# A change to a kernel

A Trainium2 kernel in raw Bass. Each change is traced through the code before it is run; then its result is given, and at the end why.

## The inputs

The reference program's inputs, by name, type and shape:

~~~text
x: float32 [4, 128, 512]
ctx_768: float32 [4, 2048, 384]
mask_BxS_bf1: bool [4, 128]
mask_BxS2_bf1: bool [4, 2048]
L0_xattn_Wq: float32 [512, 128]
L0_xattn_Wk: float32 [384, 128]
L0_xattn_Wv: float32 [384, 512]
L0_xattn_W_film_in: float32 [512, 1024]
L0_xattn_b_film_in: float32 [1024]
L0_xattn_W_film_out: float32 [512, 1024]
L0_xattn_b_film_out: float32 [1024]
L0_xattn_g_norm_in: float32 [512]
L0_xattn_b_norm_in: float32 [512]
L0_xattn_g_norm_out: float32 [512]
L0_xattn_b_norm_out: float32 [512]
L0_xattn_g_ffn: float32 [512]
L0_xattn_b_ffn: float32 [512]
L0_xattn_W1: float32 [512, 2048]
L0_xattn_b1: float32 [2048]
L0_xattn_W2: float32 [2048, 512]
L0_xattn_b2: float32 [512]
L0_xattn_log_dt: float32 [512]
L0_xattn_A_re: float32 [512, 64]
L0_xattn_A_im: float32 [512, 64]
L0_xattn_C_re: float32 [512, 64]
L0_xattn_C_im: float32 [512, 64]
L0_xattn_D_skip: float32 [512]
L0_xattn_mod_gate: float32 []
L0_attn_Wq: float32 [512, 512]
L0_attn_Wk: float32 [512, 512]
L0_attn_Wv: float32 [512, 512]
L0_attn_Wo: float32 [512, 512]
L0_ffn_gate_w: float32 [16, 512]
L0_ffn_w1: float32 [16, 512, 1024]
L0_ffn_w2: float32 [16, 1024, 512]
~~~

## The kernel

This version passes the check below. Parts that the changes do not touch are left out, as marked.

~~~python
import math
from contextlib import ExitStack
import numpy as np
import concourse.bass as bass
from concourse import mybir
P = 128
B, T, D = 4, 128, 512
G, DV = 2048, 384
XH, DH = 4, 32
TOPK = 32
NCH = 32
NST = 64
HID = 4 * D
NH = 16
E, F, CAP = 16, 1024, 80
KD = D // P
# ... lines 17 to 24 left out
ROUND = float(1.5 * 2 ** 23)
TWO_PI = 6.283185
NSLOT = E * CAP
NROW = NSLOT + 2 * B * T
NXC = NSLOT // P
NPAIR, ROWS, TAIL = E // 2, 64, CAP - 64
FIRST = 2 * CAP + TAIL
XCH = [1] + [min((2 * CAP * (m + 1) + TAIL - 1) // P + 1, NXC) for m in range(1, NPAIR)] + [NXC]
# ... lines 33 to 41 left out
for _n, _w in [("ident", P), ("diag", 4), ("off1", 1), ("sign", 1), ("mhalf", 4), ("sel", B), ("one", 1), ("slot", FIRST),
               ("expert", E), ("spare", 2 * B), ("fxa", P), ("fxb", P), ("fkp", P), ("fkb", P), ("ga", P), ("gb", P),
# ... lines 44 to 48 left out
def shape_constants():
# ... lines 50 to 72 left out
    put("tri", (q[:, None] < q[None, :]).astype(float))
    put("ones", 1.0)
    put("diag", (q[:, None] // LA % 4 == np.arange(4)[None, :]).astype(float))
    put("slot", np.arange(FIRST)[None, :])
    put("expert", np.arange(E)[None, :])
    top = (q < NST).astype(float)[:, None]
# ... lines 79 to 82 left out
    put("sel", (q[:, None] % B == np.arange(B)[None, :]).astype(float))
    put("spare", NSLOT + P * np.arange(2 * B)[None, :] + q[:, None])
# ... lines 85 to 87 left out
def build(nc, I, out, xrows, yrows, kdram):
    fp32, bf16, u32, u8 = mybir.dt.float32, mybir.dt.bfloat16, mybir.dt.uint32, mybir.dt.uint8
    ALU, ACT, AX = mybir.AluOpType, mybir.ActivationFunctionType, mybir.AxisListType
    ctx = ExitStack()
    with ctx:
        def sb(name, shape, dt=fp32):
            return ctx.enter_context(nc.sbuf_tensor(name, shape, dt))
# ... lines 95 to 98 left out
        S_ = Sems()
        X = sb("X", [P, B, D])
        XT = sb("XT", [P, B, D])
        TT = sb("TT", [P, KD, D])
# ... lines 103 to 105 left out
        KP = sb("KP", [P, D])
# ... lines 107 to 121 left out
        EV = sb("EV", [P, TOPK])
        SM = sb("SM", [P, 4, 4])
        BN = sb("BN", [P, B, 6])
        MV = sb("MV", [P, B, 2])
        VE = sb("VE", [P, B])
        RS = sb("RS", [P, B])
        TM8 = sb("TM8", [P, B], u8)
        TM = sb("TM", [P, B])
        MG = sb("MG", [P, 1])
        DSK = sb("DSK", [P, KD])
        B1 = sb("B1", [P, HID // P])
        GFF = sb("GFF", [P, KD])
        BFF = sb("BFF", [P, KD])
        MV2 = sb("MV2", [P, B, 2])
        VE2 = sb("VE2", [P, B])
        RS2 = sb("RS2", [P, B])
        NB2 = sb("NB2", [P, B])
        PR = sb("PR", [P, B, E])
        V8 = sb("V8", [P, B, 8])
        I8 = sb("I8", [P, B, 8], u32)
        I8F = sb("I8F", [P, B, 2])
# ... lines 143 to 150 stand in the diff
        WT2 = sb("WT2", [P, B, 2])
        WS = sb("WS", [P, B, 4])
        EV3 = sb("EV3", [P, 1])
        GWT = sb("GWT", [P, KD, E])
        SCU = sb("SCU", [P, B, 2], u32)
        SC2 = sb("SC2", [P, B, 2])
        OKW = sb("OKW", [P, B, 2])
        LW = sb("LW", [P, B, 2])
        LS = sb("LS", [P, B, 2])
        IDB = sb("IDB", [P, P], bf16)
        CMB = sb("CMB", [P, P], bf16)
        WM = sb("WM", [P, 4, B])
        AR_W = 37888
        AR = sb("AR", [P, AR_W])
        def at(off, *shape):
            n = int(np.prod(shape))
            assert off + n <= AR_W
            v = AR[:, off:off + n]
            if len(shape) == 2:
                v = v.rearrange("p (a b) -> p a b", b=shape[1])
            elif len(shape) == 3:
# ... lines 172 to 177 left out
        W = [at(23552, G), X[:, :, :].rearrange("p b d -> p (b d)")]
        DS = TT[:, :, :].rearrange("p k d -> p (k d)")
# ... lines 180 to 182 left out
        SA = [at(31744 + 512 * n, D) for n in range(4)] + [CCT[:, n, :] for n in range(3)] \
            + [TT[:, n, :] for n in range(3)] + [at(31744 + 512 * n, D) for n in range(2)]
# ... lines 185 to 192 left out
        KTD, DTE, RDEN = KA, KA, KP
        CAND = [KA[:, n * 256:(n + 1) * 256].rearrange("p (a b) -> p a b", b=8) for n in range(2)]
        RD = KP[:, :].rearrange("p (a b) -> p a b", b=LB)
# ... lines 196 to 202 left out
        CTT, XL = at(15360, KD, B * T), at(17408, B, D)
        U, US = [at(35840 + 512 * n, D) for n in range(4)], at(35328, D)
        GEL = at(0, HID // P, B * T)
        VEC = {n: at(11264 + 512 * k, D) for k, n in enumerate(VECS)}
        W1 = at(21504, KD, HID)
        W2 = at(29696, HID // P, D)
        WTR = at(21504, 4, KD, D)
        QA, KS, VA = at(29696, KD, B * T), at(31744, KD, B * T), at(33792, B, D)
        PB = at(35840, 4, B * T)
        PBT = at(13824, 4, B * T)
        ARC, AO = at(9728, B * T), at(19456, KD, B * T)
        ZRO = at(5632, D)
        XG = at(15872, NXC, D)
        XET = at(8192, KD, NSLOT + TAIL)
        EW = [at(0, 2, KD * F), at(29696, 2, KD * F), at(21504, 2, KD * F)]
        EW1 = [w.rearrange("p a (k n) -> p a k n", k=KD) for w in EW]
        EW2 = [w.rearrange("p a (k n) -> p a k n", k=F // P) for w in EW]
        GA = at(15872, B, 2, D)
        H, HTL = CCT[:, 0:2, :].rearrange("p a b -> p (a b)"), CCT[:, 2, :]
        HT = TT[:, 0:2, :].rearrange("p a (b c) -> p (a b) c", c=P)
        HTT = TT[:, 2, :].rearrange("p (a b) -> p a b", b=P)
        YT = [TT[:, 3, 0:256], TT[:, 3, 256:512]]
        Y = [XT[:, 0, :], XT[:, 1, :]]
        OWM, OWT = XT[:, 2, :], [XT[:, 3, :], KA[:, :]]
        OHF = at(13824, B, FIRST)
        OHM = KP[:, :].rearrange("p (a b) -> p a b", b=P)
        OHT = [v[:, :].rearrange("p (a b) -> p a b", b=P) for v in (KB, QT)]
        def c(name, rows=P):
            o, w = CONST[name]
            return CST[0:rows, o:o + w]
        ident = c("ident")
        PS = ctx.enter_context(nc.psum_tensor("PS", [P, 8, 512], fp32))
        block = ctx.enter_context(nc.Block())
        class Chain:
            def __init__(self, eng, name):
                self.eng, self.sem, self.n = eng, S_[name], 0
            def __call__(self, ins):
                self.n += 1
                ins.then_inc(self.sem, 1)
                self.eng.wait_ge(self.sem, self.n)
        @block.sync
        def _(eng):
            def load(dst, src, sem):
                eng.dma_start(dst, src).then_inc(S_[sem], 16)
            ctxv = I["ctx"].rearrange("b (j p) d -> b p j d", p=P)
            cxtv = I["ctxT"].rearrange("b (j p) g -> b p j g", p=P)
            def load_ctxT(n):
                b, k = divmod(n, GC)
# ... lines 251 to 255 left out
            load(X[:, :, :], I["x"].rearrange("b t d -> t b d"), "ld_x")
# ... lines 257 to 261 left out
            load(MU8[:, :].rearrange("p g -> p g"),
                 I["mask_ctx"].unsqueeze(0).broadcast_to([P // B, B, G]), "ld_mask")
# ... lines 264 to 276 left out
            load(GWT[:, :, :], I["gate_w"].rearrange("(k p) e -> p k e", p=P), "ld_small")
# ... lines 278 to 280 left out
            eng.dma_start(xrows[0:NSLOT, :].rearrange("(c p) d -> p c d", p=P),
                          ZRO.unsqueeze(1).broadcast_to([P, NXC, D])).then_inc(S_["st_zero"], 16)
# ... lines 283 to 320 left out
            load(X[:, :, :], I["x"].rearrange("b t d -> t b d"), "ld_x")
# ... lines 322 to 329 left out
            for n, a in enumerate(("Aq", "Ak", "Av", "Ao")):
                load(WTR[:, n, :, :], I[a].rearrange("(k p) n -> p k n", p=P), f"ld_attn{n}")
# ... lines 332 to 341 left out
            eng.wait_ge(S_["av_ps"], 4)
            load_half(1)
            eng.wait_ge(S_["o_ps"], B)
            load_half(2)
            xgv = xrows[0:NSLOT, :].rearrange("(c p) d -> p c d", p=P)
            eng.wait_ge(S_["st_x"], 16 * 2 * B)
            eng.wait_ge(S_["first_ps"], 2)
            for h in range(NXC // 2):
                lo = max(2 * h, 1)
                load(XG[:, lo:2 * h + 2, :], xgv[:, lo:2 * h + 2, :], f"ld_xg{h}")
# ... lines 352 to 357 left out
            for b in range(B):
                eng.wait_ge(S_["fin"], b + 1)
                eng.dma_start(out[b], X[:, b, :]).then_inc(S_["st_out"], 16)
            eng.wait_ge(S_["st_out"], 16 * B)
        @block.gpsimd
        def _(eng):
            link = Chain(eng, "pool_chain")
            def rstd(n, lo=0, hi=B):
                eng.wait_ge(S_["var"], n)
                eng.tensor_tensor(RS[:, lo:hi], VE[:, lo:hi], c("mhalf")[:, lo:hi], ALU.pow).then_inc(S_["rstd"], 1)
            def add_head(i):
# ... lines 369 to 372 left out
                if h == 1:
# ... lines 374 to 377 left out
                    for half in (slice(0, G // 2), slice(G // 2, G)):
                        last = eng.tensor_tensor(DS[:, half], W[0][:, half], W[1][:, half], ALU.add)
                    last.then_inc(S_["added"], 1)
                else:
                    eng.wait_ge(S_["added"], sums_until(i) - 1)
                    for half in (slice(0, G // 2), slice(G // 2, G)):
                        last = eng.tensor_tensor(DS[:, half], DS[:, half], W[i % 2][:, half], ALU.add)
                    last.then_inc(S_["added"], 1)
            def fractions(q):
                eng.wait_ge(S_["whole"], q + 1)
                eng.tensor_tensor(ZA, ZA, MA, ALU.subtract).then_inc(S_["frac"], 1)
                for half in (slice(0, LB // 2), slice(LB // 2, LB)):
                    last = eng.tensor_tensor(ZT[:, half, :], ZT[:, half, :], MGN[:, half, :], ALU.subtract)
                last.then_inc(S_["frac"], 1)
            def magnitudes(q):
# ... lines 393 to 395 left out
                for lo, hi in ((0, NST), (NST, 0)):
                    eng.dma_start(PW[hi:hi + NST], PM[lo:lo + NST]).then_inc(S_["swap"], 16)
# ... lines 398 to 401 left out
            def powers(q):
                eng.wait_ge(S_["swap"], 32 * (q + 1))
                a1, a2 = (v[:, q * P:(q + 1) * P].unsqueeze(2).broadcast_to([P, P, LA]) for v in (A1, A2))
# ... lines 405 to 411 left out
            def ratios():
                are, aim, cr, ci = (ABC[:, n, :] for n in range(4))
                tt, ts = eng.tensor_tensor, eng.tensor_scalar
                mul, add, sub = ALU.mult, ALU.add, ALU.subtract
# ... lines 416 to 423 left out
                link(tt(SA[1], SA[1], cr, sub))
                link(tt(SA[1], SA[1], RDEN[:, :], mul))
            def coefficients():
                tt, ts = eng.tensor_tensor, eng.tensor_scalar
                mul, add, sub = ALU.mult, ALU.add, ALU.subtract
                eng.wait_ge(S_["s4"], 4)
                link(ts(SA[6], SA[5], 1.0, None, add))
                link(tt(SA[4], SA[6], SA[4], mul))
                link(tt(SA[2], SA[2], SA[2], mul))
                link(ts(SA[2], SA[2], -2.0, None, mul))
# ... lines 434 to 439 left out
                link(tt(SA[2], SA[2], SA[4], sub))
                link(ts(A1, SA[2], c("sign"), 1.0, mul, mul))
# ... lines 442 to 472 left out
            eng.wait_ge(S_["gate"], 4)
# ... lines 474 to 501 left out
        def _(eng):
            link = Chain(eng, "act_chain")
            def columns(b, bank, ps, done):
                eng.wait_ge(S_[ps], b + 1)
                eng.activation(TT[:, :, b * T:(b + 1) * T], PS[:, bank, :].rearrange("p (a b) -> p a b", b=T),
                               ACT.Copy).then_inc(S_[done], 1)
# ... lines 508 to 525 left out
            def exponentials(m):
# ... lines 527 to 532 left out
                for i, v, a in pair:
                    link(eng.activation(a[:, 2:3], a[:, 1:2], ACT.Ln, scale=float(XH)))
# ... lines 535 to 541 left out
            def attended_rows(b, part):
                for k in part:
# ... lines 544 to 554 left out
            def lag_turns(q):
# ... lines 556 to 558 left out
                for k in range(LA):
                    eng.activation(ZA[:, :, k], ut, ACT.Identity, bias=c("off1"), scale=float(LB * k))
            def step_turns(q):
                ut = UT[:, q * P:(q + 1) * P]
                for k in range(LB):
                    last = eng.activation(ZT[:, k, :], ut, ACT.Identity, bias=c("off1"), scale=float(k))
                last.then_inc(S_["turn"], 1)
            def powers(q):
# ... lines 567 to 570 left out
                eng.preload_act_table_set("natural_log_exp_and_others")
                for k in range(LA):
                    last = eng.activation(MA[:, :, k], al, ACT.Exp, scale=float(LB * k))
                last.then_inc(S_["trig"], 1)
                for k in range(LB):
                    last = eng.activation(MGN[:, k, :], al, ACT.Exp, scale=float(k))
                last.then_inc(S_["trig"], 1)
            def text_columns(b, bank):
                eng.wait_ge(S_["tr_ps"], b + 1)
                eng.activation(TT[:, :, b * T:(b + 1) * T], PS[:, bank, :].rearrange("p (a b) -> p a b", b=T),
# ... lines 581 to 605 left out
            eng.preload_act_table_set("natural_log_exp_and_others")
            for m in range(NPH + 1):
# ... lines 608 to 628 left out
                else:
                    for part in ((0, 1), (2, 3)):
                        if m + 1 < NPH:
                            scores(m + 1, part)
                        if m == 0 and part[0]:
                            exponentials(0)
                        if q + 1 < B:
                            context_keys(q + 1, part)
# ... lines 637 to 655 left out
            for v in (BFI, BFO):
                eng.activation(v[:, 0, :], v[:, 0, :], ACT.Identity, bias=c("one"), scale=MG[:, 0:1])\
                   .then_inc(S_["gate"], 1)
                eng.activation(v[:, 1, :], v[:, 1, :], ACT.Copy, scale=MG[:, 0:1]).then_inc(S_["gate"], 1)
# ... lines 660 to 667 left out
            for dst, bank in ((KA, 4), (KP, 5), (KB, 7)):
                eng.activation(dst[:, :], PS[:, bank, :], ACT.Copy).then_inc(S_["spec"], 1)
            def ffn_columns(b):
                eng.wait_ge(S_["th_ps"], b + 1)
                for k in range(KD):
                    last = eng.activation(TT[:, k, b * T:(b + 1) * T], PS[:, 5, k * P:(k + 1) * P], ACT.Identity,
# ... lines 674 to 682 left out
            for b in range(3):
                columns(b, 4 + b % 2, "ta_ps", "ta_sb")
# ... lines 685 to 689 left out
            def exponents(u):
                for j in range(4):
                    eng.wait_ge(S_["a_shift"], 4 * u + j + 1)
                    eng.activation(PB[:, j, :], PB[:, j, :], ACT.Exp, scale=SCALE).then_inc(S_["a_exp"], 1)
            def row_reciprocals(u):
                eng.wait_ge(S_["av_ps"], u + 1)
                if u:
                    eng.wait_ge(S_["ao_sb"], u)
                link(eng.activation(ARC, PS[:, 7, :], ACT.Ln))
                eng.activation(ARC, ARC, ACT.Exp, scale=-1.0).then_inc(S_["a_rec"], 1)
            def weights(u, part):
                for j in part:
                    eng.wait_ge(S_["pt_ps"], 4 * u + j + 1)
                    if u and j == 0:
                        eng.wait_ge(S_["av_ps"], u)
                    eng.activation(PBT[:, j, :], PS[:, 4 + j % 2, :], ACT.Copy).then_inc(S_["pt_sb"], 1)
            for n in range(3):
                projected(n)
            columns(3, 5, "ta_ps", "ta_sb")
            for n in range(3, 6):
                projected(n)
            eng.preload_act_table_set("natural_log_exp_and_others")
            exponents(0)
            projected(6)
            projected(7)
            for u in range(4):
                weights(u, (0, 1))
                if u:
                    row_reciprocals(u - 1)
                weights(u, (2, 3))
                if u + 1 < 4:
                    exponents(u + 1)
                if u + 2 < 4:
# ... lines 723 to 735 stand in the diff
                               .rearrange("p (a b) -> p a b", b=FIRST), ACT.Copy).then_inc(S_["first_sb"], 1)
            def pair_gelu(m):
                eng.wait_ge(S_["m1_ps"], m + 1)
                if m:
                    eng.wait_ge(S_["ht_ps"], 3 * m)
                eng.activation(H[:, 0:512], PS[:, 4, :], ACT.Gelu).then_inc(S_["h_sb"], 1)
                eng.activation(H[:, 512:1024], PS[:, 5, :], ACT.Gelu).then_inc(S_["h_sb"], 1)
                eng.activation(HTL, PS[:, 6, :], ACT.Gelu).then_inc(S_["h_sb"], 1)
            pair_gelu(0)
            for m in range(NPAIR):
                if m + 1 < NPAIR:
                    pair_gelu(m + 1)
                y, yt, st = Y[m % 2], YT[m % 2], f"st_y{m % 2}"
                eng.wait_ge(S_["m2_ps"], m + 1)
                if m >= 2:
                    eng.wait_ge(S_[st], 16 * 6 * (m // 2))
                eng.activation(y, PS[:, m % 2, :], ACT.Copy).then_inc(S_["y_sb"], 1)
                eng.activation(yt, PS[:, 2, 0:256], ACT.Copy).then_inc(S_["y_sb"], 1)
                if m + 1 < NPAIR:
                    eng.wait_ge(S_["y_sb"], 2 * (m + 1))
                    for x in range(2):
                        r = (2 * m + x) * CAP
                        eng.dma_start(yrows[r:r + ROWS, :], y[ROWS * x:ROWS * x + ROWS, :]).then_inc(S_[st], 16)
                        for n in range(2):
                            q = ROWS * x + 32 * n
                            eng.dma_start(yrows[r + ROWS:r + CAP, 256 * n:256 * n + 256], yt[q:q + TAIL, :])\
                               .then_inc(S_[st], 16)
        @block.vector
        def _(eng):
# ... lines 765 to 767 left out
            def stats(src, b):
                count[0] += 1
                link(eng.bn_stats(out=BN[:, b, :], in_=src[:, b, :]))
                link(eng.bn_aggr(out=MV[:, b, :], in_=BN[:, b, :]))
                eng.tensor_scalar(VE[:, b:b + 1], MV[:, b, 1:2], EPS, None, ALU.add).then_inc(S_["var"], 1)
                return count[0]
            def normal(src, b, n, gain=None, bias=None, done=None):
                eng.wait_ge(S_["rstd"], n)
                last = eng.tensor_scalar(XL[:, b, :], src[:, b, :], MV[:, b, 0:1], RS[:, b:b + 1],
                                         ALU.subtract, ALU.mult)
                if gain is not None:
                    link(last)
                    link(eng.tensor_tensor(XL[:, b, :], XL[:, b, :], gain, ALU.mult))
                    last = eng.tensor_tensor(XL[:, b, :], XL[:, b, :], bias, ALU.add)
                if done:
                    last.then_inc(S_[done], 1)
                else:
                    link(last)
            def exact(i):
# ... lines 787 to 793 left out
                exact_link(eng.tensor_scalar(XW, XW, TAKEN, None, ALU.is_equal))
# ... lines 795 to 819 left out
            def settle(m):
                for g in range(4):
                    last = eng.reduce_sum(FQ[:, g:g + 1], FL[32 * g:32 * g + 32, :], AX.X)
                link(last)
                link(eng.reduce_max(FT[:, 0:1], FQ[:, :], AX.X))
                link(eng.transpose(FTT[:, :], FT[:, :]))
                link(eng.reduce_max(FM[0:1, :], FTT[0:1, :], AX.X))
# ... lines 827 to 844 left out
            def diagonal(q):
                eng.wait_ge(S_["g_ps"], q + 1)
                m = c("diag").unsqueeze(1).broadcast_to([P, P, 4])
                link(eng.tensor_tensor(GD.rearrange("p (a b) -> p a b", b=4),
                                       PS[:, 7, :].rearrange("p (a b) -> p a b", b=4), m, ALU.mult))
                eng.reduce_sum(RD[:, GRPS * q:GRPS * (q + 1), :],
                               GD.rearrange("p (a b c) -> p a b c", b=LB, c=4), AX.X).then_inc(S_["diag"], 1)
            eng.wait_ge(S_["ld_x"], 16)
            first = stats(X, 0)
            count[0] += 1
            for b in range(1, B):
                link(eng.bn_stats(out=BN[:, b, :], in_=X[:, b, :]))
# ... lines 857 to 859 left out
            for b in range(B):
                eng.wait_ge(S_["rstd"], min(b, 1) + first)
                eng.tensor_scalar(XT[:, b, :], X[:, b, :], MV[:, b, 0:1], RS[:, b:b + 1],
# ... lines 863 to 873 left out
            tt, ts = eng.tensor_tensor, eng.tensor_scalar
            mul, add, sub = ALU.mult, ALU.add, ALU.subtract
            link(tt(UT, DTE[:, :], aim, mul))
            ts(UT, UT, 1.0 / (2 * math.pi), None, mul).then_inc(S_["ut"], 1)
            link(tt(AL, DTE[:, :], are, mul))
            eng.wait_ge(S_["ut"], 1)
            link(ts(SA[0], UT, 0.5, None, mul))
            link(ts(SA[1], SA[0], ROUND, -ROUND, add, add))
            link(tt(SA[2], SA[0], SA[1], sub))
            link(ts(SA[1], UT, ROUND, -ROUND, add, add))
            tt(SA[3], UT, SA[1], sub).then_inc(S_["phase"], 1)
# ... lines 885 to 887 left out
            link(ts(RDEN[:, :], RDEN[:, :], 0.5, None, mul))
# ... lines 889 to 909 left out
            def modulate(b):
                xl = XL[:, b, :]
# ... lines 912 to 914 left out
                link(tt(xl, xl, US, mul))
                link(tt(xl, PS[:, 1, :], xl, add))
                tt(xl, xl, BFI[:, 1, :], add).then_inc(S_["x2"], 1)
            def last_powers():
                eng.wait_ge(S_["swap"], 32 * 4)
                a1, a2 = (v[:, 3 * P:4 * P].unsqueeze(2).broadcast_to([P, P, LA]) for v in (A1, A2))
                link(tt(PM, PM, a1, mul))
                link(tt(PW, PW, a2, mul))
                tt(PM, PM, PW, sub).then_inc(S_["powers"], 1)
            last_powers()
            eng.wait_ge(S_["powers"], 4)
            eng.wait_ge(S_["gate"], 4)
# ... lines 927 to 931 left out
            for b in range(B):
# ... lines 933 to 935 left out
                link(tt(U[0], U[0], U[1], sub))
                link(tt(U[2], PS[:, 2, :], KB[:, :], mul))
                link(tt(U[3], PS[:, 3, :], KP[:, :], mul))
                tt(U[2], U[2], U[3], add).then_inc(S_["yf"], 1)
                if b:
                    normal(XT, b - 1, 3 + b, done="xl")
# ... lines 942 to 951 left out
                stats(XT, b)
            normal(XT, 3, 7, done="xl")
# ... lines 954 to 956 left out
            for b in range(B):
                eng.wait_ge(S_["f2_ps"], b + 1)
                tt(XT[:, b, :], XT[:, b, :], PS[:, b, :], add).then_inc(S_["f2_sb"], 1)
                eng.wait_ge(S_["f2_sb"], b + 1)
                normal(XT, b, stats(XT, b), VEC["g_out"], VEC["b_out"])
                link(tt(X[:, b, :], X[:, b, :], XL[:, b, :], add))
                normal(X, b, stats(X, b), done="xl")
            def shift(u):
                for j in range(4):
                    n = 4 * u + j
                    s = PS[:, j, :].rearrange("p (a b) -> p a b", b=T)
                    eng.wait_ge(S_["as_ps"], n + 1)
                    link(eng.reduce_max(WM[:, j, :], s, AX.X))
                    if u:
                        eng.wait_ge(S_["pt_ps"], n - 3)
                    tt(PB[:, j, :].rearrange("p (a b) -> p a b", b=T), s,
                       WM[:, j, :].unsqueeze(2).broadcast_to([P, B, T]), sub).then_inc(S_["a_shift"], 1)
            shift(0)
            for u in range(4):
                if u + 1 < 4:
                    shift(u + 1)
                eng.wait_ge(S_["a_rec"], u + 1)
                tt(AO[:, u, :], PS[:, 6, :], ARC, mul).then_inc(S_["ao_sb"], 1)
# ... lines 980 to 1021 stand in the diff
            link(tt(WT2[:, :, :], V8[:, :, 0:2], WS[:, :, 0:1].broadcast_to([P, B, 2]), mul))
            link(tt(WT2[:, :, :], WT2[:, :, :], OKW[:, :, :], mul))
            for x in range(2):
                link(ts(LW[:, :, :], I8F[:, :, :], float(E - 2 + x), None, ALU.is_equal))
                link(tt(LW[:, :, :], LW[:, :, :], WT2[:, :, :], mul))
                link(tt(LS[:, :, x], LW[:, :, 0], LW[:, :, 1], add))
                link(tt(WT2[:, :, :], WT2[:, :, :], LW[:, :, :], sub))
            link(eng.memset(OHT[0], 0.0))
            link(eng.memset(OHT[1], 0.0))
# ... lines 1031 to 1040 stand in the diff
                lo = max(n * P, FIRST)
                eng.wait_ge(S_["xg_ps"], n)
                eng.tensor_copy(XET[:, :, lo:(n + 1) * P], PS[:, (3, 7)[g % 2], :]
                                .rearrange("p (a b) -> p a b", b=P)[:, :, lo - n * P:P]).then_inc(S_["tg_sb"], 1)
            for n, dst in enumerate((OWM, OWT[0], OWT[1])):
                eng.wait_ge(S_["ow_ps"], n + 1)
                eng.tensor_copy(dst, PS[:, (3, 7)[n % 2], :]).then_inc(S_["tg_sb"], 1)
            for m in range(NPAIR):
                for n in range(XCH[m], XCH[m + 1]):
                    row_columns(n, GRP[m] + n - XCH[m])
                for j, dst in enumerate((HT[:, 0:4, :], HT[:, 4:8, :], HTT)):
                    g = GRP[m + 1] - 3 + j
                    eng.wait_ge(S_["ht_ps"], 3 * m + j + 1)
                    eng.tensor_copy(dst, PS[:, (3, 7)[g % 2], :].rearrange("p (a b) -> p a b", b=P))\
                       .then_inc(S_["tg_sb"], 1)
            for b in range(B):
                eng.wait_ge(S_[f"ld_g{b}"], 32)
                for k in range(2):
                    link(eng.scalar_tensor_tensor(out=X[:, b, :], in0=GA[:, b, k, :], scalar=WT2[:, b, k:k + 1],
                                                  in1=X[:, b, :], op0=mul, op1=add))
            for b in range(B):
                eng.wait_ge(S_["last_ps"], b + 1)
                tt(X[:, b, :], X[:, b, :], PS[:, (4, 5, 3, 7)[b], :], add).then_inc(S_["fin"], 1)
        @block.tensor
        def _(eng):
            mm = eng.matmul
# ... lines 1067 to 1073 left out
            def queries(lo, hi):
                eng.wait_ge(S_["tr_sb"], hi)
                for k in range(KD):
                    last = mm(PS[:, 6, lo * T:hi * T], WQ[:, k, :], TT[:, k, lo * T:hi * T],
                              start=k == 0, stop=k == KD - 1)
                last.then_inc(S_["q_ps"], 1)
            def columns(b, bank, xl, done):
                eng.wait_ge(S_["xl"], xl + b + 1)
                for k in range(KD):
                    last = tr(PS[:, bank, k * P:(k + 1) * P], XL[:, b, k * P:(k + 1) * P])
                last.then_inc(S_[done], 1)
            def context_keys(b, chunks):
                for k in chunks:
                    n = GC * b + k
                    slot = n if n < 4 else n % 2
                    eng.wait_ge(S_[f"ld_cxt{slot}"], 16 * (n // 2 if n >= 4 else 1) if slot < 2 else 16)
                    if n >= 2:
                        eng.wait_ge(S_["kt_sb"], n - 1)
                    for j in range(KV):
                        last = mm(PS[:, 4 + n % 2, :], WK[:, j, :], CXT[slot][:, j, :],
                                  start=j == 0, stop=j == KV - 1)
                    last.then_inc(S_["kt_ps"], 1)
            def scores(m, chunks):
                b = m // 2
                t = slice(b * T, (b + 1) * T)
                eng.wait_ge(S_["q_sb"], 1 + min(b, 1))
                for k in chunks:
                    n, cols = GC * m + k, slice(k * 512, k * 512 + 512)
# ... lines 1102 to 1104 left out
                    for j in range(2):
                        h = 2 * (m % 2) + j
                        r = slice(DH * h, DH * h + DH)
                        mm(PS[:, 2 * (k % 2) + j, :], QT[r, t], KT[b % 2][r, cols], start=True, stop=False)
                    for j in range(2):
                        h = 2 * (m % 2) + j
                        r = slice(DH * h, DH * h + B)
                        last = mm(PS[:, 2 * (k % 2) + j, :], SELB[r, b:b + 1].broadcast_to([B, P]), MROW[r, cols], start=False, stop=True)
                    last.then_inc(S_["s_ps"], 1)
            def attended_rows(b, part):
# ... lines 1115 to 1117 left out
                for k in part:
# ... lines 1119 to 1124 left out
            def context_rows(b):
                eng.wait_ge(S_["at_sb"], 4 * (b + 1))
                for g in range(GT):
                    if g % 4 == 0:
                        eng.wait_ge(S_[f"ld_ctx{g // 4}"], 16 * (b + 1))
                    last = mm(PS[:, 6, 0:DV], AT[:, g, :], CTX[:, g, :], start=g == 0, stop=g == GT - 1)
# ... lines 1131 to 1136 left out
            def lags(q):
# ... lines 1138 to 1141 left out
                for g in range(GRPS):
                    for j in range(4):
                        d = slice(16 * g + 4 * j, 16 * g + 4 * j + 4)
                        last = mm(PS[32 * j:32 * j + 32, 7, 64 * g:64 * g + 64],
# ... lines 1146 to 1160 left out
            for m in range(NPH + 1):
# ... lines 1162 to 1172 left out
                else:
                    for part in ((0, 1), (2, 3)):
                        if m + 1 < NPH:
                            scores(m + 1, part)
                        if q + 1 < B:
                            context_keys(q + 1, part)
# ... lines 1179 to 1189 left out
            def film(b, w, bank, sem):
                for j in range(2):
                    for k in range(KD):
                        last = mm(PS[:, bank + j, :], CTT[:, k, b * T:(b + 1) * T], w[k][:, j * D:(j + 1) * D],
# ... lines 1194 to 1203 left out
            def transform(b):
                eng.wait_ge(S_["x2"], b + 1)
                eng.wait_ge(S_["yf"], b)
                for n, m in enumerate(("fxa", "fxb")):
                    last = mm(PS[:, 2 + n, :], c(m), XL[:, b, :], start=True, stop=True)
                last.then_inc(S_["xf_ps"], 1)
            def inverse(b):
                eng.wait_ge(S_["yf"], b + 1)
                eng.wait_ge(S_["x3"], b)
                mm(PS[:, 4, :], c("ga"), U[0], start=True, stop=False)
                mm(PS[:, 4, :], c("gb"), U[2], start=False, stop=True).then_inc(S_["y_ps"], 1)
# ... lines 1215 to 1217 left out
            for k in range(KD):
                for j in range(KV):
                    last = mm(PS[:, k, 0:3 * T], WV[:, j, k * P:(k + 1) * P], CCT[:, j, 0:3 * T],
# ... lines 1221 to 1235 left out
            for k in range(KD):
                for j in range(KV):
                    last = mm(PS[:, 0, k * T:(k + 1) * T], WV[:, j, k * P:(k + 1) * P], CCT[:, j, 3 * T:B * T],
# ... lines 1239 to 1241 left out
            for m, bank in (("fxa", 4), ("fkp", 5), ("fkb", 7)):
                last = mm(PS[:, bank, :], c(m), KTD[:, :], start=True, stop=True)
# ... lines 1244 to 1249 left out
            for b in range(1, B):
# ... lines 1251 to 1257 left out
                columns(b - 1, 5, 0, "th_ps")
            def up(f, lo, hi):
                for k in range(KD):
                    last = mm(PS[:, f % 8, lo * T:hi * T], W1[:, k, f * P:(f + 1) * P], TT[:, k, lo * T:hi * T],
# ... lines 1262 to 1268 left out
            columns(3, 5, 0, "th_ps")
# ... lines 1270 to 1277 left out
            for b in range(B):
                for f in range(HID // P):
                    last = mm(PS[:, b, :], GEL[:, f, b * T:(b + 1) * T], W2[:, f, :], start=f == 0, stop=f == HID // P - 1)
                last.then_inc(S_["f2_ps"], 1)
                if b:
                    if b == 3:
                        eng.wait_ge(S_["ta_sb"], 1)
                    columns(b - 1, 4 + (b - 1) % 2, B, "ta_ps")
            def project(n):
# ... lines 1287 to 1289 left out
                for k in range(KD):
                    if a == "v":
                        last = mm(PS[:, PROJ_BANK[n], :], TT[:, k, u * P:(u + 1) * P], WTR[:, 2, k, :],
                                  start=k == 0, stop=k == KD - 1)
                    else:
                        last = mm(PS[:, PROJ_BANK[n], :], WTR[:, "qk".index(a), k, u * P:(u + 1) * P], TT[:, k, :],
# ... lines 1296 to 1298 left out
                eng.wait_ge(S_[f"ld_attn{n}"], 16)
            eng.wait_ge(S_["ta_sb"], 3)
            for n in range(3):
                project(n)
            columns(3, 5, B, "ta_ps")
            eng.wait_ge(S_["ta_sb"], B)
            for n in range(3, 6):
                project(n)
            eng.wait_ge(S_["f2_sb"], B)
            def block_scores(u):
                eng.wait_ge(S_["qkv_sb"], 5 if u == 0 else 6 + 2 * u)
                for j in range(4):
                    if u:
                        eng.wait_ge(S_["a_shift"], 4 * u - 3 + j)
                    mm(PS[:, j, :].rearrange("p (a b) -> p a b", b=T), IDB[:, :],
                       CMB[:, :].unsqueeze(1).broadcast_to([P, B, T]), start=True, stop=False)
                for b in range(B):
                    t = slice(b * T, (b + 1) * T)
                    for j in range(4):
                        r = slice(DH * j, DH * j + DH)
# ... lines 1319 to 1326 stand in the diff
                        eng.wait_ge(S_["pt_sb"], n - 1)
# ... lines 1328 to 1333 stand in the diff
                eng.wait_ge(S_["qkv_sb"], min(10 + 2 * u, 12))
                eng.wait_ge(S_["pt_sb"], 4 * (u + 1))
                for b in range(B):
                    t = slice(b * T, (b + 1) * T)
                    for j in range(4):
                        r, h = slice(DH * j, DH * j + DH), 4 * u + j
                        mm(PS[r, 6, t], VA[:, b, DH * h:DH * h + DH], PBT[:, j, t], start=True, stop=True)
                for j in range(4):
                    r = slice(DH * j, DH * j + DH)
                    last = mm(PS[r, 7, :], c("ones")[:, 0:DH], PBT[:, j, :], start=True, stop=True)
                last.then_inc(S_["av_ps"], 1)
            eng.wait_ge(S_["maskb"], 3)
# ... lines 1346 to 1383 stand in the diff
                              start=j == 0, stop=j == b)
            last.then_inc(S_["rk_ps"], 1)
            def row_columns(n, g):
                eng.wait_ge(S_[f"ld_xg{n // 2}"], 16)
                if g >= 2:
                    eng.wait_ge(S_["tg_sb"], g - 1)
                for k in range(KD):
                    last = tr(PS[:, (3, 7)[g % 2], k * P:(k + 1) * P], XG[:, n, k * P:(k + 1) * P])
                last.then_inc(S_["xg_ps"], 1)
            def pair_up(m):
                w, a, s = EW1[UP[m] % 3], 2 * m * CAP, UP[m]
                eng.wait_ge(S_[f"ld_e{s % 3}"], 32 * (s // 3 + 1))
                if m:
                    eng.wait_ge(S_["tg_sb"], GRP[m] - 3)
                    eng.wait_ge(S_["h_sb"], 3 * m)
                else:
                    eng.wait_ge(S_["first_sb"], 2)
                for j in range(2):
                    for k in range(KD):
                        for q in range(4):
                            x, at_ = q // 2, a + CAP * (q // 2) + 32 * (q % 2)
                            mm(PS[32 * q:32 * q + 32, 4 + j, :], XET[:, k, at_:at_ + 32],
                               w[:, x, k, 512 * j:512 * j + 512], start=k == 0, stop=k == KD - 1)
                for k in range(KD):
                    for q in range(4):
                        x, j, at_ = q // 2, q % 2, a + CAP * (q // 2) + ROWS
                        last = mm(PS[32 * q:32 * q + 32, 6, :], XET[:, k, at_:at_ + 32],
                                  w[:, x, k, 512 * j:512 * j + 512], start=k == 0, stop=k == KD - 1)
                last.then_inc(S_["m1_ps"], 1)
            def pair_down(m):
                w, s = EW2[DOWN[m] % 3], DOWN[m]
                eng.wait_ge(S_[f"ld_e{s % 3}"], 32 * (s // 3 + 1))
                eng.wait_ge(S_["tg_sb"], GRP[m + 1])
                if m:
                    eng.wait_ge(S_["y_sb"], 2 * m)
                for f in range(F // P):
                    for q in range(4):
                        mm(PS[32 * q:32 * q + 32, m % 2, :], HT[:, f, 32 * q:32 * q + 32], w[:, q // 2, f, :],
                           start=f == 0, stop=f == F // P - 1)
                for f in range(F // P):
                    for q in range(4):
                        x, n = q // 2, q % 2
                        at_ = ROWS * x + 32 * (f // 4)
# ... lines 1427 to 1433 stand in the diff
                    for b in range(B):
                        last = mm(PS[:, j, x * FIRST:(x + 1) * FIRST], XL[:, b, k * P:(k + 1) * P], OHF[:, b, :],
                                  start=b == 0, stop=b == B - 1)
                last.then_inc(S_["first_ps"], 1)
            pair_up(0)
            eng.wait_ge(S_["ohl"], 1)
            for n, src in enumerate((OHM, OHT[0], OHT[1])):
                if n == 2:
                    eng.wait_ge(S_["tg_sb"], 1)
                for b in range(B):
                    last = tr(PS[:, (3, 7)[n % 2], b * P:(b + 1) * P], src[:, b, :])
                last.then_inc(S_["ow_ps"], 1)
            for m in range(NPAIR):
                for n in range(XCH[m], XCH[m + 1]):
                    row_columns(n, GRP[m] + n - XCH[m])
                eng.wait_ge(S_["h_sb"], 3 * (m + 1))
                for j in range(3):
                    g = GRP[m + 1] - 3 + j
                    eng.wait_ge(S_["tg_sb"], g - 1)
                    for f in range(4):
# ... lines 1454 to 1460 left out
            for b in range(B):
                t, bank = slice(b * T, (b + 1) * T), (4, 5, 3, 7)[b]
                mm(PS[:, bank, :], OWM[:, t], Y[(NPAIR - 1) % 2], start=True, stop=False)
                mm(PS[:, bank, 0:256], OWT[0][:, t], YT[(NPAIR - 1) % 2], start=False, stop=False)
                mm(PS[:, bank, 256:512], OWT[1][:, t], YT[(NPAIR - 1) % 2], start=False, stop=True)\
# ... lines 1466 to 1476 left out
def kernel(**inputs):
# ... lines 1478 to 1502 left out
    yrows = nc.dram_tensor("expert_rows", (NSLOT - 2 * CAP, D), _mybir.dt.float32, kind="Internal").ap()
# ... lines 1504 to 1507 left out
~~~

## The check

Each version is built for the chip and then run in the instruction-level simulator with its race detector on. The run must end, and the outputs must be finite and agree with the reference within bounds. A version can fail by a data race, a semaphore race, a deadlock, NaN or inf, wrong values, a read of memory that it has not written, or a refusal by the build. The simulator fills memory that was never written with NaN and refuses most reads of bytes that still belong to an earlier tile.

## Change 1, to the kernel above

~~~diff
--- before.py
+++ after.py
@@ -143,8 +143,8 @@
         OH = sb("OH", [P, B, 2, E])
         PICK = sb("PICK", [P, B, E], bf16)
         TRIB = sb("TRIB", [P, P], bf16)
-        RK = sb("RK", [P, B, E])
         RT = sb("RT", [P, B, E])
+        RF = sb("RF", [P, B, E])
         R2 = sb("R2", [P, B, 2])
         SL = sb("SL", [P, B, 2])
         SLU = sb("SLU", [P, B, 2], u32)
@@ -723,13 +723,14 @@
                     projected(8 + 2 * u)
                     projected(9 + 2 * u)
             row_reciprocals(3)
-            for b in range(B):
-                columns(b, b % 2, "tm_ps", "tm_sb")
+            eng.preload_act_table_set("sigmoid_and_others")
+            for b in range(B):
+                columns(b, 4 + b % 2, "tm_ps", "tm_sb")
             eng.wait_ge(S_["lg_ps"], 1)
-            eng.activation(PR[:, 0:3, :], PS[:, 2, 0:3 * E].rearrange("p (a b) -> p a b", b=E), ACT.Sigmoid)\
+            eng.activation(PR[:, 0:3, :], PS[:, 6, 0:3 * E].rearrange("p (a b) -> p a b", b=E), ACT.Sigmoid)\
                .then_inc(S_["probs"], 1)
             eng.wait_ge(S_["lg_ps"], 2)
-            eng.activation(PR[:, 3, :], PS[:, 3, 0:E], ACT.Sigmoid).then_inc(S_["probs"], 1)
+            eng.activation(PR[:, 3, :], PS[:, 7, 0:E], ACT.Sigmoid).then_inc(S_["probs"], 1)
             for j in range(2):
                 eng.wait_ge(S_["first_ps"], j + 1)
                 eng.activation(XET[:, 2 * j:2 * j + 2, 0:FIRST], PS[:, j, 0:2 * FIRST]
@@ -980,42 +981,43 @@
                 eng.wait_ge(S_["ao_sb"], u + 1)
             for b in range(B):
                 eng.wait_ge(S_["o_ps"], b + 1)
-                link(tt(X[:, b, :], X[:, b, :], PS[:, 4 + b, :], add))
-                stats(X, b)
-                normal(X, b, 16 + b, done="xl")
+                link(tt(X[:, b, :], X[:, b, :], PS[:, b, :], add))
+                n = stats(X, b)
+                if b:
+                    normal(X, b - 1, n - 1, done="xl")
+            normal(X, B - 1, n, done="xl")
             for b in range(B):
                 eng.wait_ge(S_["probs"], 1 + b // 3)
                 link(eng.max(V8[:, b, :], PR[:, b, :]))
                 link(eng.max_index(I8[:, b, :], V8[:, b, :], PR[:, b, :]))
-            link(eng.tensor_copy(I8F[:, :, :], I8[:, :, 0:2]))
+                if b >= 2:
+                    r = slice(0, 3) if b == 2 else slice(3, B)
+                    n = r.stop - r.start
+                    link(eng.tensor_copy(I8F[:, r, :], I8[:, r, 0:2]))
+                    for k in range(2):
+                        link(tt(OH[:, r, k, :], c("expert").unsqueeze(1).broadcast_to([P, n, E]),
+                                I8F[:, r, k:k + 1].broadcast_to([P, n, E]), ALU.is_equal))
+                    tt(PICK[:, r, :], OH[:, r, 0, :], OH[:, r, 1, :], add).then_inc(S_["pick"], 1)
+            eng.wait_ge(S_["pick"], 2)
+            eng.wait_ge(S_["rk_ps"], 1)
+            link(eng.scalar_tensor_tensor(out=RT[:, :, :], in0=PS[:, 6, 0:B * E].rearrange("p (a b) -> p a b", b=E),
+                                          scalar=1.0, in1=PICK[:, :, :], op0=add, op1=mul))
+            for x, lo, w in ((0, 0, CAP), (1, CAP, CAP), (2, 2 * CAP, TAIL)):
+                tt(OHF[:, :, lo:lo + w], c("slot")[:, 1:w + 1].unsqueeze(1).broadcast_to([P, B, w]),
+                   RT[:, :, x:x + 1].broadcast_to([P, B, w]), ALU.is_equal).then_inc(S_["ohf"], 1)
             for k in range(2):
-                link(tt(OH[:, :, k, :], c("expert").unsqueeze(1).broadcast_to([P, B, E]),
-                        I8F[:, :, k:k + 1].broadcast_to([P, B, E]), ALU.is_equal))
-            tt(PICK[:, :, :], OH[:, :, 0, :], OH[:, :, 1, :], add).then_inc(S_["pick"], 1)
-            eng.wait_ge(S_["pick"], 1)
-            eng.wait_ge(S_["rk_ps"], 1)
-            link(eng.tensor_copy(RK[:, :, :], PS[:, 6, 0:B * E].rearrange("p (a b) -> p a b", b=E)))
-            for k in range(2):
-                link(tt(RT[:, :, :], RK[:, :, :], OH[:, :, k, :], mul))
-                link(eng.reduce_sum(R2[:, :, k], RT[:, :, :], AX.X))
-            link(ts(OKW[:, :, :], R2[:, :, :], float(CAP), None, ALU.is_lt))
+                link(tt(RF[:, :, :], RT[:, :, :], OH[:, :, k, :], mul))
+                link(eng.reduce_sum(R2[:, :, k], RF[:, :, :], AX.X))
+            link(ts(OKW[:, :, :], R2[:, :, :], float(CAP + 1), None, ALU.is_lt))
             spare = c("spare").rearrange("p (a b) -> p a b", b=2)
             link(eng.scalar_tensor_tensor(out=SL[:, :, :], in0=I8F[:, :, :], scalar=float(CAP), in1=R2[:, :, :],
                                           op0=mul, op1=add))
-            link(tt(SC2[:, :, :], SL[:, :, :], spare, sub))
+            link(eng.scalar_tensor_tensor(out=SC2[:, :, :], in0=SL[:, :, :], scalar=-1.0, in1=spare, op0=add, op1=sub))
             link(tt(SC2[:, :, :], SC2[:, :, :], OKW[:, :, :], mul))
             link(tt(SC2[:, :, :], SC2[:, :, :], spare, add))
             eng.tensor_copy(SCU[:, :, :], SC2[:, :, :]).then_inc(S_["slots"], 1)
-            eng.wait_ge(S_["av_ps"], 4)
-            for b in range(B):
-                link(ts(OHF[:, b, :], c("slot"), SC2[:, b, 0:1], None, ALU.is_equal))
-                eng.scalar_tensor_tensor(out=OHF[:, b, :], in0=c("slot"), scalar=SC2[:, b, 1:2], in1=OHF[:, b, :],
-                                         op0=ALU.is_equal, op1=add).then_inc(S_["ohf"], 1)
-            link(ts(SL[:, :, :], SL[:, :, :], float(NSLOT - 2 * CAP - 1), None, ALU.min))
+            link(ts(SL[:, :, :], SL[:, :, :], -1.0, float(NSLOT - 2 * CAP - 1), add, ALU.min))
             eng.tensor_copy(SLU[:, :, :], SL[:, :, :]).then_inc(S_["gslots"], 1)
-            link(ts(RT[:, :, :], RK[:, :, :], 1.0, None, add))
-            link(tt(RT[:, :, :], RT[:, :, :], PICK[:, :, :], mul))
-            link(ts(RT[:, :, :], RT[:, :, :], -1.0, None, add))
             link(tt(WS[:, :, 0], V8[:, :, 0], V8[:, :, 1], add))
             link(ts(WS[:, :, 0], WS[:, :, 0], 1e-6, None, add))
             link(eng.reciprocal(WS[:, :, 0], WS[:, :, 0]))
@@ -1031,10 +1033,10 @@
             for b in range(B):
                 for x in range(2):
                     rank, w = RT[:, b, E - 2 + x:E - 1 + x], LS[:, b, x:x + 1]
-                    link(ts(OHM[:, b, ROWS * x:ROWS * x + ROWS], c("slot")[:, 0:ROWS], rank, w, ALU.is_equal, mul))
+                    link(ts(OHM[:, b, ROWS * x:ROWS * x + ROWS], c("slot")[:, 1:ROWS + 1], rank, w, ALU.is_equal, mul))
                     for n in range(2):
                         q = ROWS * x + 32 * n
-                        link(ts(OHT[n][:, b, q:q + TAIL], c("slot")[:, ROWS:CAP], rank, w, ALU.is_equal, mul))
+                        link(ts(OHT[n][:, b, q:q + TAIL], c("slot")[:, ROWS + 1:CAP + 1], rank, w, ALU.is_equal, mul))
             link(eng.memset(XET[:, :, NSLOT:NSLOT + TAIL], 0.0))
             eng.memset(EV3[:, :], 0.0).then_inc(S_["ohl"], 1)
             def row_columns(n, g):
@@ -1319,8 +1321,8 @@
                         last = mm(PS[:, j, t], QA[r, u, t], KS[r, u, t], start=False, stop=b == B - 1)
                         if b == B - 1:
                             last.then_inc(S_["as_ps"], 1)
-            def block_transposes(u):
-                for j in range(4):
+            def block_transposes(u, part):
+                for j in part:
                     n = 4 * u + j
                     eng.wait_ge(S_["a_exp"], n + 1)
                     if n >= 2:
@@ -1328,6 +1330,14 @@
                     for b in range(B):
                         last = tr(PS[:, 4 + j % 2, b * P:(b + 1) * P], PB[:, j, b * T:(b + 1) * T])
                     last.then_inc(S_["pt_ps"], 1)
+            def output(b, ks):
+                t = slice(b * T, (b + 1) * T)
+                if ks[0] == 0:
+                    eng.wait_ge(S_["a_shift"], 13 + b)
+                for k in ks:
+                    last = mm(PS[:, b, :], AO[:, k, t], WTR[:, 3, k, :], start=k == 0, stop=k == KD - 1)
+                if ks[-1] == KD - 1:
+                    last.then_inc(S_["o_ps"], 1)
             def block_values(u):
                 if u:
                     eng.wait_ge(S_["ao_sb"], u)
@@ -1346,38 +1356,45 @@
             block_scores(0)
             project(6)
             project(7)
-            for u in range(4):
-                block_transposes(u)
-                if u + 1 < 4:
-                    block_scores(u + 1)
+            for u in range(3):
+                block_transposes(u, range(4))
+                block_scores(u + 1)
                 if u + 2 < 4:
                     if u:
                         eng.wait_ge(S_["ao_sb"], u)
                     project(8 + 2 * u)
                     project(9 + 2 * u)
                 block_values(u)
+            eng.wait_ge(S_["ao_sb"], 2)
+            output(0, (0, 1))
+            block_transposes(3, (0,))
+            output(1, (0, 1))
+            block_transposes(3, (1,))
+            output(2, (0, 1))
+            block_transposes(3, (2, 3))
+            output(3, (0, 1))
+            block_values(3)
+            output(0, (2,))
+            output(1, (2,))
             eng.wait_ge(S_["ao_sb"], 4)
+            output(0, (3,))
+            output(1, (3,))
+            output(2, (2, 3))
+            output(3, (2, 3))
             def gate(b):
                 eng.wait_ge(S_["tm_sb"], b + 1)
                 for k in range(KD):
-                    last = mm(PS[:, 2 + b // 3, b % 3 * E:(b % 3 + 1) * E], TT[:, k, b * T:(b + 1) * T], GWT[:, k, :],
+                    last = mm(PS[:, 6 + b // 3, b % 3 * E:(b % 3 + 1) * E], TT[:, k, b * T:(b + 1) * T], GWT[:, k, :],
                               start=k == 0, stop=k == KD - 1)
                 return last
             eng.wait_ge(S_["ld_small"], 16 * 7)
             for b in range(B):
-                for k in range(KD):
-                    last = mm(PS[:, 4 + b, :], AO[:, k, b * T:(b + 1) * T], WTR[:, 3, k, :], start=k == 0, stop=k == KD - 1)
-                last.then_inc(S_["o_ps"], 1)
                 if b >= 2:
-                    columns(b - 2, b % 2, 2 * B, "tm_ps")
-            eng.wait_ge(S_["tm_sb"], 1)
-            columns(2, 0, 2 * B, "tm_ps")
-            for b in range(B - 1):
-                last = gate(b)
-            last.then_inc(S_["lg_ps"], 1)
-            columns(3, 1, 2 * B, "tm_ps")
+                    gate(b - 2)
+                columns(b, 4 + b % 2, 2 * B, "tm_ps")
+            gate(2).then_inc(S_["lg_ps"], 1)
             gate(3).then_inc(S_["lg_ps"], 1)
-            eng.wait_ge(S_["pick"], 1)
+            eng.wait_ge(S_["pick"], 2)
             for b in range(B):
                 for j in range(b + 1):
                     last = mm(PS[:, 6, b * E:(b + 1) * E], TRIB[:, :] if j == b else ONEB[:, :], PICK[:, j, :],
@@ -1427,7 +1444,7 @@
                         last = mm(PS[32 * q:32 * q + 32, 2, 0:256], HTT[:, f % 4, at_:at_ + 32],
                                   w[:, x, f, 256 * n:256 * n + 256], start=f == 0, stop=f == F // P - 1)
                 last.then_inc(S_["m2_ps"], 1)
-            eng.wait_ge(S_["ohf"], B)
+            eng.wait_ge(S_["ohf"], 3)
             for j in range(2):
                 for x in range(2):
                     k = 2 * j + x
~~~

### Trace

1. Hunks in order.
   - `RK` goes and `RF` arrives with the same shape.
   - Scalar preloads the sigmoid set. Its tm `columns` move from banks 0/1 to 4/5, and the gate reads move from banks 2/3 to 6/7.
   - Vector reads the attention output from banks 0-3 instead of 4-7 and staggers `normal` one b behind `stats`. It publishes `pick` twice, builds `RT` as rank+1, fills `OHF` in three expert slabs (`ohf` 3) and drops the `av_ps` 4 wait.
   - `OHM`/`OHT` compare against shifted slot columns.
   - PE gets `block_transposes(u, part)` and `output(b, ks)`, interleaved around u=3. The gates and tm columns are reordered, and the waits become `pick` 2 and `ohf` 3.

2. `output` into banks 0-3. Could PE overwrite scores that Vector still reads? `eng.wait_ge(S_["a_shift"], 13 + b)`: shift(3) increments `a_shift` to 12+j+1 on the subtract of bank j, after the linked max. For b=0 that is 13 for bank 0; for b=3 it is 16 for bank 3. Bank b is therefore free at its first `start`. The four groups lie in four banks, so no `start` clears another group's bits, as the Trainium skill's PSUM page requires.

3. AO operands.
   - k=0,1 follow `ao_sb` 2.
   - k=2 runs after `block_values(3)`, whose first wait is `ao_sb` 3.
   - k=3 follows `ao_sb` 4.
   - Calls per b are (0,1),(2,),(3,) for b=0,1 and (0,1),(2,3) for b=2,3, so each k occurs once. `o_ps` rises in the order b=0..3, matching `o_ps` b+1 on Vector.

4. Does the new PE order deadlock?
   - `ao_sb` 2 needs `a_rec` 2, which Scalar gives after weights(2,(0,1)). Those need `pt_ps` 10 and `av_ps` 2, both already issued.
   - `a_shift` 13..16 come from shift(3), needing `as_ps` 13..16 and `pt_ps` 9..12, both from the u=2 trip.
   - Transposes n=12..15 need `a_exp` 13..16 and `pt_sb` 11..14. `exponents(3)` gives the former before weights(3). `pt_sb` 13 needs `pt_ps` 13 and `av_ps` 3, available. `pt_sb` 14 needs `pt_ps` 14, issued before part (2,3).
   - Scalar runs row_reciprocals(2) between, needing `av_ps` 3 and `ao_sb` 2.
   - `block_values(3)` needs `ao_sb` 3 (from `a_rec` 3) and `pt_sb` 16. There is no cycle.

5. tm columns in banks 4/5. The last reader there is the `PBT` copy, and `block_values(3)` waits `pt_sb` 16. On PE: columns(0,4), columns(1,5); gate(0) waits `tm_sb` 1, then columns(2,4); gate(1) waits `tm_sb` 2, then columns(3,5). Each reuse follows Scalar's read of that bank. gate(2) and gate(3) wait 3 and 4, which Scalar's four copies supply without needing `lg_ps`.

6. Gates in banks 6/7. Vector's AO product read bank 6 and Scalar's Ln read bank 7; `ao_sb` 4 covers both, since the product waits on `a_rec`. Gates 0-2 write bank 6 one after another, each group finished before the next `start`, in columns 0-47. `lg_ps` 1 rides on gate(2), so Scalar reads bank 6 while gate(3) writes bank 7. `rk` writes bank 6 again after `pick` 2, which lies behind both `probs`. `pair_up(0)` uses bank 6 after `first_sb` 2, behind `ohf` 3, behind Vector's linked read of bank 6. Bank 7 is next written after `ohl`, also later than `probs`.

7. Later users of banks 0-3. `xl` 2B+b+1 follows Vector's read of bank b, and PE waits for all four in `columns`, before `first_ps` (banks 0,1), `pair_down` and the transposes into bank 3. Closed.

8. Staggered normalisation. Is `n` the old 16+b? `normal(XT, 3, 7)` is followed by eight `stats` calls, 8 to 15, and their returned values served as correct waits, so `stats(X,0)` returns 16. For b=1, `n` is 17 and `normal(X,0,16)` runs; the last call is `normal(X,3,19)`. `MV` and `RS` are indexed by b. The Pool calls that issue `rstd` are left out. Their lo/hi range matters, since a whole-range write of RS could now meet Vector's read; the printed `rstd(n, lo=0, hi=B)` permits per-b ranges.

9. `pick` twice. At b=2, r=0:3, n=3, after `probs` 1; at b=3, r=3:4, n=1, after `probs` 2. Shapes are `[P,n,E]` on all operands. `I8F` and `OH` are linked before use. Vector and PE both wait 2, so the whole of `PICK` is ready.

10. Rank arithmetic.
    - `(PS + 1.0) * PICK` gives rank+1 for a pick, otherwise 0. It takes one PSUM and one SBUF input, which the PSUM page permits.
    - Slot slices 1..80, 1..80 and 1..16 against experts 0, 1, 2 fill columns 0-79, 80-159, 160-175: exactly FIRST=176, and the old one-hot of e*80+rank. Zero matches none.
    - `R2` is rank+1; `< 81` is rank<80.
    - `SC2` starts as SL-1-spare, and `SLU` uses min(SL-1, limit).
    - `OHM` uses 1..64 and `OHT` 65..80, both against rank+1. `RT` is no longer altered before `OHM`; `RF` takes the products and is written before its reduce.
    All values agree.

11. The removed `av_ps` 4 wait: `OHF` at 13824..14528 lies over `PBT`. Does anything else order it? Vector waits `a_rec` 4, which Scalar issues after `av_ps` 4; `rk_ps` also comes from PE after block_values(3), and matmuls complete in program order. Ordered.

12. Weight loads. `load_half(2)` onto WTR waits `o_ps` 4, after the last `output` read. `load_half(1)` waits `av_ps` 4, and the QA, KS, VA and PB reads all precede that on PE. XG covers XL and AO but waits `first_ps` 2 and `st_x`.

13. The preload names `sigmoid_and_others`, a set listed on the skill's ScalarE page, which also says copy sits in every set. Gelu afterwards needs a switch; the page says a load is placed before any activation needing one. The wait on Ao's load (`ld_attn`) sits partly in left-out lines, before the blocks.

14. Nothing found fails. The riskiest new access is the early `output` into banks 0-3, closed by `eng.wait_ge(S_["a_shift"], 13 + b)`. The remaining doubt is the unprinted Pool `rstd` range. The forecast is that this version will pass.

Verdict before the run: it passes the check (chance of passing: 88 in 100).

### Result

The version passed the check.

## Why change 1 passed

A near version failed with a data race:

~~~text
PsumBankConflict: PSUM bank conflict (core 0): PE WRITE(PS) and the earlier DVE READ(PS) both use PSUM bank 6, partitions 0-31, and nothing orders them: the earlier instruction is DVE instruction #995 and engine PE is only synchronized with DVE instructions through #994.
Prior Instruction I-3494 : DVE TensorCopy out=[dt.float32@RK_set:[[64, 128], [1, 64]]] in=[dt.float32@PS_set+3072:[[4096, 128], [1, 64]]]  update:S[dve_chain]++1
[cut]
~~~

From that version to this one:

~~~diff
--- before.py
+++ after.py
@@ -144,6 +144,6 @@
         PICK = sb("PICK", [P, B, E], bf16)
         TRIB = sb("TRIB", [P, P], bf16)
-        RK = sb("RK", [P, B, E])
         RT = sb("RT", [P, B, E])
+        RF = sb("RF", [P, B, E])
         R2 = sb("R2", [P, B, 2])
         SL = sb("SL", [P, B, 2])
@@ -226,5 +226,4 @@
         OWM, OWT = XT[:, 2, :], [XT[:, 3, :], KA[:, :]]
         OHF = at(13824, B, FIRST)
-        RF = KP[:, 0:B * E].rearrange("p (a b) -> p a b", b=E)
         OHM = KP[:, :].rearrange("p (a b) -> p a b", b=P)
         OHT = [v[:, :].rearrange("p (a b) -> p a b", b=P) for v in (KB, QT)]
@@ -1007,17 +1006,16 @@
                 tt(OHF[:, :, lo:lo + w], c("slot")[:, 1:w + 1].unsqueeze(1).broadcast_to([P, B, w]),
                    RT[:, :, x:x + 1].broadcast_to([P, B, w]), ALU.is_equal).then_inc(S_["ohf"], 1)
-            link(eng.tensor_copy(RK[:, :, :], PS[:, 6, 0:B * E].rearrange("p (a b) -> p a b", b=E)))
             for k in range(2):
-                link(tt(RF, RK[:, :, :], OH[:, :, k, :], mul))
-                link(eng.reduce_sum(R2[:, :, k], RF, AX.X))
-            link(ts(OKW[:, :, :], R2[:, :, :], float(CAP), None, ALU.is_lt))
+                link(tt(RF[:, :, :], RT[:, :, :], OH[:, :, k, :], mul))
+                link(eng.reduce_sum(R2[:, :, k], RF[:, :, :], AX.X))
+            link(ts(OKW[:, :, :], R2[:, :, :], float(CAP + 1), None, ALU.is_lt))
             spare = c("spare").rearrange("p (a b) -> p a b", b=2)
             link(eng.scalar_tensor_tensor(out=SL[:, :, :], in0=I8F[:, :, :], scalar=float(CAP), in1=R2[:, :, :],
                                           op0=mul, op1=add))
-            link(tt(SC2[:, :, :], SL[:, :, :], spare, sub))
+            link(eng.scalar_tensor_tensor(out=SC2[:, :, :], in0=SL[:, :, :], scalar=-1.0, in1=spare, op0=add, op1=sub))
             link(tt(SC2[:, :, :], SC2[:, :, :], OKW[:, :, :], mul))
             link(tt(SC2[:, :, :], SC2[:, :, :], spare, add))
             eng.tensor_copy(SCU[:, :, :], SC2[:, :, :]).then_inc(S_["slots"], 1)
-            link(ts(SL[:, :, :], SL[:, :, :], float(NSLOT - 2 * CAP - 1), None, ALU.min))
+            link(ts(SL[:, :, :], SL[:, :, :], -1.0, float(NSLOT - 2 * CAP - 1), add, ALU.min))
             eng.tensor_copy(SLU[:, :, :], SL[:, :, :]).then_inc(S_["gslots"], 1)
             link(tt(WS[:, :, 0], V8[:, :, 0], V8[:, :, 1], add))
~~~

The place most easily broken is PSUM bank 6. Vector must finish reading the rank sums there before PE reuses the bank in `pair_up(0)`. PE's ordering goes through `ohf`: it waits 3, issues `first_ps`, Scalar answers with `first_sb`, and `pair_up(0)` waits for 2 of those.

In this version the only Vector read of the rank sums is the `scalar_tensor_tensor` that writes `RT`. It is wrapped in `link`, so it completes before the three `OHF` instructions that increment `ohf`. Everything later uses `RT` in SBUF: `RF` is `RT` times `OH`, and the +1 is absorbed by `float(CAP + 1)` and the two -1.0 terms.

The near version kept `link(eng.tensor_copy(RK[:, :, :], PS[:, 6, ...` after those three increments. The message fits: the earlier instruction is that copy, DVE #995, and PE is synchronized only through #994, likely the third `ohf` increment. The PE writer is not printed; `pair_up(0)` is likely. The old kernel also copied to `RK`, but linked before its `ohf` increments.

The deciding rule is in the message (same bank and partitions, unordered) and in the PSUM page, which asks for a guard by bank and quadrant.

On a chip. No chip run of this version is shown, and a pass in the simulator leaves that open.

The trace in hindsight. The forecast was right. Step 6 decided it: `pair_up(0)` uses bank 6 "behind `ohf` 3, behind Vector's linked read of bank 6", which is exactly the order the near version lacked. Step 14 named another access, the early `output` into banks 0-3, as riskiest; that one is closed by `a_shift` 13 to 16 as step 2 counted. Step 10's recount holds: 80+80+16 = 176 columns. 

Step 8 left the Pool `rstd` ranges open, in left-out lines, and step 13 the wait on the load of `Ao`, which is only partly in left-out lines; step 12 leans on the unprinted body of `load_half`. The simulator pass settles these for the check only.

To carry over. When a change moves a semaphore increment earlier on an engine, list every later read of a PSUM bank on that engine and check that none follows the increment through which PE is released to rewrite the bank.
